# A change to a kernel

A Trainium2 kernel in raw Bass. Each change is traced through the code before it is run; then its result is given, and at the end why.

## The inputs

From the reference program:

~~~python
kernel_name = 'mk_gnn_preln_d2_gnn_r8_20d13c'
~~~

The reference program's inputs, by name, type and shape:

~~~text
x: float32 [1250, 512]
src: int32 [20000]
dst: int32 [20000]
L0_gnn_norm1_g: float32 [512]
L0_gnn_norm1_b: float32 [512]
L0_gnn_norm2_g: float32 [512]
L0_gnn_norm2_b: float32 [512]
L0_gnn_W_conv: float32 [512, 512]
L0_gnn_b_conv: float32 [512]
L0_gnn_Wq: float32 [512, 512]
L0_gnn_Wk: float32 [512, 512]
L0_gnn_Wv: float32 [512, 512]
L0_gnn_Wo: float32 [512, 512]
L0_gnn_proj: float32 [256, 64]
L1_gnn_eps: float32 []
L1_gnn_W1: float32 [512, 1024]
L1_gnn_b1: float32 [1024]
L1_gnn_g1: float32 [1024]
L1_gnn_be1: float32 [1024]
L1_gnn_W2: float32 [1024, 512]
L1_gnn_b2: float32 [512]
L1_gnn_g2: float32 [512]
L1_gnn_be2: float32 [512]
~~~

## The kernel

This version passes the check below. Parts that the changes do not touch are left out, as marked.

~~~python
from contextlib import ExitStack
import concourse.bass as bass
from concourse import mybir
F32 = mybir.dt.float32
F32R = mybir.dt.float32r
F16 = mybir.dt.float16
F8 = mybir.dt.float8e4
I32 = mybir.dt.int32
U8 = mybir.dt.uint8
ALU = mybir.AluOpType
ACT = mybir.ActivationFunctionType
AX = mybir.AxisListType
P = 128
KIB = 1024
N, D, HID, E = 1250, 512, 1024, 20000
HEADS, DH, M, MAXN = 8, 64, 256, 256
LN_EPS = BN_EPS = 1e-5
KEPS = 1e-6
T = 10
L = N // T
FB = D // P
# ... lines 22 to 25 left out
Q = 4
W = 50
NW = N // W
# ... lines 29 to 39 left out
NPAR = sum(n for _, n in PARAMS)
PAR0 = {}
# ... lines 42 to 53 stand in the diff
        if c + 1 < NC:
            out += [("A", f, c + 1) for f in range(FB)]
        out += [("C", f, c) for f in range(FB)]
    return out
# ... lines 58 to 63 stand in the diff
        place[name] = (bank, used[bank])
# ... lines 65 to 72 stand in the diff
        take(f"B{f}{c}", n)
    for i in range(T):
# ... lines 75 to 91 left out
PLACE = plan_banks()
W1_AT = (3, 7)
OUT_TILES = [(0, 4), (4, 8), (8, 10)]
class Own:
    def __init__(self, eng, sem):
        self.eng, self.sem, self.n = eng, sem, 0
    def mark(self, ins):
        self.n += 1
        ins.then_inc(self.sem, 1)
        return self.n
    def after(self, n):
        self.eng.wait_ge(self.sem, n)
    def step(self, ins):
        self.after(self.mark(ins))
def gnn_kernel(nc, x, src, dst, params, eps, w_conv, wq, wk, wv, wo, proj, w1, w2, out):
    with ExitStack() as ctx:
        sems = {}
        def sem(name):
            if name not in sems:
                sems[name] = ctx.enter_context(nc.semaphore(name))
            return sems[name]
        def place(name, shape, dt, kib):
            pad = nc.sbuf_tensor(name + "_at", [P, int(kib * KIB)], U8)
            pad.__enter__()
            it = nc.sbuf_tensor(name, shape, dt)
            t = it.__enter__()
            it.__exit__(None, None, None)
            pad.__exit__(None, None, None)
            return t
# ... lines 121 to 124 left out
        ident = place("ident", [P, P], F32, 4.5)
# ... lines 126 to 147 left out
        bn_t = place("bn_t", [P, HB], F32, 87.125)
# ... lines 149 to 155 stand in the diff
        nbq = place("nbq", [P, HEADS, 2], F32, 87.5625)
        qmax = place("qmax", [P, HEADS, 2], F32, 87.625)
        zden = place("zden", [P, 2, 4], F32, 87.6875)
        diag = place("diag", [P, 2, HEADS, 2], F32, 87.75)
# ... lines 160 to 162 left out
        hh = place("hh", [L, T, D], F16, 45)
        hl = place("hl", [L, T, D], F16, 55)
        hT = place("hT", [P, FB, N], F32, 65)
        S = place("S", [CH, P, NCH + G], F16, 88)
        ring = place("ring", [CH, G, CODES], F16, 130)
        tqk = place("tqk", [P, 2, FB, MAXN], F32, 138)
        sq = place("sq", [P, 2, FB, MAXN], F32, 146)
        wA = place("wA", [P, FB, D], F32, 154)
        wB = place("wB", [P, FB, D], F32, 162)
        vaug = place("vaug", [P, 2, HEADS, DH + 1], F32, 170)
        attn = place("attn", [P, 2, D], F32, 174.25)
# ... lines 174 to 183 stand in the diff
        kf = place("kf", [P, 4, 2, M], F32, 182.25)
        qf = place("qf", [P, 2, 2, M], F32, 190.25)
        qfT = place("qfT", [P, 2, 2, MAXN], F32, 194.25)
        kv = place("kv", [P, HEADS, 2, DH + 1], F32, 198.25)
        projT = place("projT", [P, M], F32, 203.25)
# ... lines 189 to 199 left out
        wc_hi = place("wc_hi", [P, FB, D], F32R, 182.25)
        wc_lo = place("wc_lo", [P, FB, D], F32R, 190.25)
# ... lines 202 to 216 left out
        full = [sem(f"full{i}") for i in range(8)]
        free = [sem(f"free{i}") for i in range(8)]
        def open_group(eng, name):
            bank, turn = PLACE[name]
            if turn:
                eng.wait_ge(free[bank], turn)
            return banks[bank]
        def close_group(ins, name):
            ins.then_inc(full[PLACE[name][0]], 1)
        def read_group(eng, name):
            bank, turn = PLACE[name]
            eng.wait_ge(full[bank], turn + 1)
# ... lines 229 to 234 stand in the diff
        out_t = out.rearrange("(t l) d -> l t d", l=L)
# ... lines 236 to 241 stand in the diff
        def _(sp):
            for a, d in enumerate((dst_t, src_t)):
                sp.dma_start(edge[:, a, 0, :], d[0:P, :]).then_inc(sem("d_edge"), 16)
# ... lines 245 to 261 stand in the diff
                sp.dma_start(x1[:, 5 * half:5 * half + 5, :],
                             x_t[5 * half:5 * half + 5].rearrange("t l d -> l t d")).then_inc(sem(f"d_x1{half}"), 16)
            sp.wait_ge(full[PLACE["C32"][0]], PLACE["C32"][1] + 1)
            sp.dma_start(w1_s[:], w_t(w1)[:, 0:2, :]).then_inc(sem("d_w1"), 16)
            sp.wait_ge(sem("s_w1"), 1)
            sp.dma_start(w1_s[:], w_t(w1)[:, 2:4, :]).then_inc(sem("d_w1"), 16)
            sp.wait_ge(sem("s_w1"), 2)
            for f in range(FB):
                if f == 1:
                    sp.wait_ge(sem("s_x1h"), T)
                    sp.wait_ge(sem("s_hlb"), T)
                    sp.wait_ge(full[PLACE["g9"][0]], PLACE["g9"][1] + 1)
                if f == 2:
                    sp.wait_ge(full[PLACE["Z72"][0]], PLACE["Z72"][1] + 1)
                sp.dma_start(w2_s[f][:], w_t(w2)[:, :, f * P:(f + 1) * P]).then_inc(sem(f"d_w2{f}"), 16)
            for f in range(FB - 1):
                sp.wait_ge(sem("s_out"), 3 * (f + 1))
                sp.dma_start(out_t[:, :, f * P:(f + 1) * P], x1[:, :, f * P:(f + 1) * P])\
                  .then_inc(sem("d_out"), 16)
            for j, (t0, t1) in enumerate(OUT_TILES):
                sp.wait_ge(sem("s_out"), 3 * (FB - 1) + j + 1)
                sp.dma_start(out_t[:, t0:t1, (FB - 1) * P:], x1[:, t0:t1, (FB - 1) * P:]).then_inc(sem("d_out"), 16)
            sp.wait_ge(sem("d_out"), 16 * (FB - 1 + len(OUT_TILES)))
        @block.gpsimd
        def _(pool):
# ... lines 287 to 309 left out
            pool.memset(half2[0:DH, 0:1], 0.5).then_inc(c, 1)
            pool.wait_ge(c, NCONST - 1)
            pool.memset(half2[DH:P, 1:2], 0.5).then_inc(c, 1)
            pool.wait_ge(c, NCONST)
            pool.memset(vaug[:, :, :, DH:], 1.0).then_inc(sem("s_vones"), 1)
# ... lines 315 to 317 left out
            def row_scales(i, n, done):
# ... lines 319 to 321 left out
                pool.tensor_scalar(b, ln_tmp[:, 1, i:i + n], -1.0, None, ALU.mult).then_inc(done, 1)
            def batch_scales(k, n, g, b, done):
# ... lines 324 to 327 left out
                pool.tensor_tensor(t, b, bn_tmp[:, 0, k:k + n], ALU.subtract).then_inc(done, 1)
            def low_rows(i):
                pool.wait_ge(sem("s_hh"), i + 1)
                pool.tensor_tensor(hl[:, i, :], hring[:, i % HR, :], hh[:, i, :], ALU.subtract)\
                    .then_inc(sem("s_hl"), 1)
# ... lines 333 to 369 stand in the diff
                    c0, w = COLS[ci]
# ... lines 371 to 377 left out
            def add_rows(i):
                pool.wait_ge(sem("s_hb"), i + 1)
                pool.wait_ge(sem("s_hhb"), i + 1)
                pool.tensor_tensor(x1[:, i, :], x1[:, i, :], hring1[:, i % 3, :], ALU.add).then_inc(sem("s_x1h"), 1)
# ... lines 382 to 408 left out
            for f in range(FB):
                pool.wait_ge(sem("s_mvu"), f + 1)
# ... lines 411 to 416 stand in the diff
            for a in range(2):
                act.dma_start(proj_d[:, :, a * DH:(a + 1) * DH], proj.rearrange("(a p) d -> p a d", p=P))\
                   .then_inc(sem("d_par"), 16)
            act.dma_start(eps_col[:], eps.broadcast_to([P, 1])).then_inc(sem("d_par"), 16)
            def copy(o, i, scale=1.0):
                return act.activation(o, i, ACT.Copy, scale=scale)
            def rows_T(i):
# ... lines 424 to 429 stand in the diff
                if i >= HR:
                    act.wait_ge(sem("s_hl"), i - HR + 1)
# ... lines 432 to 439 stand in the diff
                    rows_T(int(name[2]))
                elif name == "PT":
# ... lines 442 to 444 left out
                elif name[0] == "V":
                    nt = int(name[1])
# ... lines 447 to 449 left out
                elif name in ("Q0", "Q1", "K0", "K1"):
                    a, f = "QK".index(name[0]), 2 * int(name[1])
# ... lines 452 to 507 stand in the diff
                    c0, w = COLS[ci]
                    act.wait_ge(sem("s_agf"), n + 1)
                    copy(agg_hi[:, f, c0:c0 + w], aggf[:, n % 4, 0:w]).then_inc(sem("s_agh"), 1)
# ... lines 511 to 521 left out
            for i in range(T):
                act.wait_ge(sem("s_rsb"), i + 1)
                if i >= 3:
                    act.wait_ge(sem("s_x1h"), i - 2)
                    act.wait_ge(sem("s_hlb"), i - 2)
                    act.wait_ge(full[7], PLACE[f"g{i - 3}"][1] + 1)
                act.activation(hring1[:, i % 3, :], x1[:, i, :], ACT.Relu,
                               bias=ln_b[:, i:i + 1], scale=ln_s[:, i:i + 1]).then_inc(sem("s_hb"), 1)
                act.activation(hh[:, i, :], x1[:, i, :], ACT.Relu,
                               bias=ln_b[:, i:i + 1], scale=ln_s[:, i:i + 1]).then_inc(sem("s_hhb"), 1)
# ... lines 532 to 581 left out
            def u_norm(f):
# ... lines 583 to 585 left out
                for t0, t1 in OUT_TILES:
                    act.activation(orr[:, f % 2, t0 * L:t1 * L], ur[:, f % 2, t0 * L:t1 * L], ACT.Relu,
                                   bias=bn_t[:, f:f + 1], scale=bn_s[:, f:f + 1]).then_inc(sem("s_o"), 1)
# ... lines 589 to 599 left out
        def _(dve):
# ... lines 601 to 612 left out
            def row_stats(i):
                dve.wait_ge(sem(f"d_x{i // 2}"), 16)
                own.step(dve.bn_stats(st_row[:, i % 2, :], x_tile(i)))
# ... lines 616 to 623 stand in the diff
            n_slo = dve.tensor_copy(slo[:, 0:NCH], ps[0:CH, NCH:2 * NCH])
            free_group(n_slo, "codes")
# ... lines 626 to 630 left out
            dve.wait_ge(free[PLACE["ranges"][0]], PLACE["ranges"][1] + 1)
# ... lines 632 to 638 left out
            dve.sem_inc(sem("s_ranges"), 1)
            dve.tensor_tensor(rng_f[:, 3:4], rng_f[:, 2:3], rng_f[:, 1:2], ALU.subtract).then_inc(sem("s_span"), 1)
# ... lines 641 to 643 left out
            dve.wait_ge(free[PLACE["codes"][0]], PLACE["codes"][1] + 1)
# ... lines 645 to 648 left out
                free_group(dve.tensor_reduce(most[:], ps[0:1, 0:NW], AX.X, ALU.max), "SPAN")
            def attention(name):
                if name == "SPAN":
                    span()
                elif name == "DG":
                    ps = read_group(dve, name)
# ... lines 655 to 674 stand in the diff
                    z = zden[:, :, :].rearrange("p a (h n) -> p a h n", h=2)
                    own.step(dve.tensor_scalar(z[:, 0], ps[:, :, :, DH], KEPS, None, ALU.add))
                    own.step(dve.reciprocal(z[:, 1], z[:, 0]))
                    for h in range(2):
                        o = attn[:, :, (2 * g + h) * DH:(2 * g + h + 1) * DH]
                        zz = zden[:, 1, 2 * h:2 * h + 2].unsqueeze(2).broadcast_to([P, 2, DH])
                        ins = dve.tensor_tensor(o, ps[:, h, :, 0:DH], zz, ALU.mult)
                    free_group(ins, name)
# ... lines 683 to 689 stand in the diff
                    n_deg[0] = own.mark(dve.reciprocal(rdb[:, c0:c0 + w], rdb[:, c0:c0 + w]))
                    dve.sem_inc(free[PLACE[name][0]], 1)
                elif name[:2] == "WO":
# ... lines 693 to 703 left out
                    dve.sem_inc(free[PLACE[name][0]], 1)
# ... lines 705 to 716 left out
            def low_counts(t):
                if t == 1:
                    dve.wait_ge(sem("s_atlo0"), 1)
                with dve.If_lt(big_r, span_r):
                    if t < 1:
                        dve.wait_ge(sem("s_atlo0"), 1)
                    dve.wait_ge(sem("s_at"), t + 1)
# ... lines 724 to 732 stand in the diff
                dve.reg_add(need_r, hi_r, G - 1)
# ... lines 734 to 741 left out
                with dve.Fori(lo, hi, G) as i:
                    for j in range(G):
                        if j % Q == 0:
                            dve.reg_add(taken, taken, Q)
                            dve.wait_ge(sem("s_slot"), dve.snap(taken, min_val=Q, max_val=1 << 20))
                        ins = dve.tensor_scalar(ring[:, j, :], iota_code[0:CH], code[:, bass.ds(i + j, 1)],
                                                float(-CODES * t), ALU.subtract, ALU.is_equal)
                        if j % Q == Q - 1:
                            ins.then_inc(sem("s_hot"), 1)
# ... lines 751 to 757 stand in the diff
                    if not 0 <= n < FB * NC:
                        continue
                    f, ci = divmod(n, NC)
                    if n == 0:
                        for i in range(T):
                            dve.wait_ge(free[PLACE[f"hT{i}"][0]], PLACE[f"hT{i}"][1] + 1)
                    c0, w = COLS[ci]
                    own.mark(feature_stats(f, ci, hT[:, f, c0:c0 + w]))
                if t == STATS_AT + FB * NC // 2:
                    own.after(own.n)
                    for f in range(FB):
# ... lines 769 to 780 stand in the diff
            n = 0
            def finish_agg():
                f, ci, k, mark = pend.pop(0)
# ... lines 784 to 787 left out
                dve.scalar_tensor_tensor(aggf[:, k % 4, 0:w], indb[:, c0:c0 + w], bn_t[:, f:f + 1],
                                         tmpr[:, k % 2, 0:w], ALU.mult, ALU.add).then_inc(sem("s_agf"), 1)
            for kind, f, ci in CONV:
                c0, w = COLS[ci]
                name = f"{kind}{f}{ci}"
                if kind == "A":
# ... lines 794 to 796 left out
                    mark = own.mark(dve.scalar_tensor_tensor(tmpr[:, n % 2, 0:w], ps[:, 0:w], bn_s[:, f:f + 1],
# ... lines 798 to 801 left out
                    dve.sem_inc(free[PLACE[name][0]], 1)
# ... lines 803 to 858 left out
            def z_stats(b, ci):
                c0, w = COLS[ci]
                bank, turn = PLACE[f"Z{b}{ci}"]
# ... lines 862 to 897 left out
            for f in range(FB):
                for ci in range(NC):
                    c0, w = COLS[ci]
                    bank, turn = PLACE[f"U{f}{ci}"]
# ... lines 902 to 912 left out
        def _(pe):
            def mm(o, l, r, start, stop):
                return pe.matmul(o, l, r, start=start, stop=stop, skip_group_check=True)
# ... lines 916 to 930 left out
            def turn_rows(i, rows, slots, h_done, name):
# ... lines 932 to 935 left out
                close_group(ins, name)
            hT_ready = [False]
# ... lines 938 to 943 stand in the diff
                    close_group(mm(open_group(pe, name)[0:1, 0:NW], rng_f[:, 3:4], ident[0:NW, 0:NW], True, True), name)
# ... lines 945 to 952 left out
                if name == "PT":
                    pe.wait_ge(sem("d_par"), 64)
                    ps = open_group(pe, name)
                    for a in range(2):
                        pe.transpose(ps[:, a * P:(a + 1) * P], proj_d[:, a, :], ident[:])
# ... lines 958 to 969 stand in the diff
                        f = 2 * int(name[1]) + j
# ... lines 971 to 973 left out
                elif name[0] == "D" and name != "DG":
# ... lines 975 to 981 stand in the diff
                    ps = open_group(pe, name)
                    ins = accumulate([(ps[:, 0:w], [(ones16[0:L, :], AT[:, k, c0:c0 + w]) for k in range(T)],
                                       [(ones16[0:L, :], ATlo[:, k, c0:c0 + w]) for k in range(T)])])[0]
                elif name == "DG":
# ... lines 986 to 988 left out
                    for a in range(2):
                        for f in range(FB):
                            for n in range(2):
# ... lines 992 to 1006 stand in the diff
                        h = 2 * g + j
                        for m in range(2):
                            for n in range(2):
# ... lines 1010 to 1026 stand in the diff
                        for n in range(2):
                            for m in range(2):
                                ins = mm(ps[:, j, n, :], qfT[:, h % 2, m, n * P:(n + 1) * P], kv[:, h, m, :],
                                         m == 0, m == 1)
                elif name[:2] == "AT":
                    nt = int(name[2])
                    released("O3")
                    ps = open_group(pe, name)
# ... lines 1035 to 1048 stand in the diff
                for ps, pairs, _ in groups:
                    mm(ps, *pairs[0], True, False)
# ... lines 1051 to 1067 left out
            pe.sem_inc(sem("s_slot"), G)
            rest_r = pe.alloc_register("further_chunks_pe")
            def count_body(ps, i, opens):
                for j in range(G):
# ... lines 1072 to 1074 left out
                    ins = mm(ps[:, 0:CODES], S[:, :, bass.ds(i + j, 1)].rearrange("e l c -> e (l c)"),
                             ring[:, j, :], opens and j == 0, False)
# ... lines 1077 to 1087 stand in the diff
                with pe.If_lt(rest_r, hi_r):
                    with pe.Fori(pe.snap(rest_r, min_val=G, max_val=NCH), hi, G) as i:
# ... lines 1090 to 1102 stand in the diff
                n = 0
                for k in ks:
# ... lines 1105 to 1118 left out
            for kind, f, ci in CONV:
# ... lines 1120 to 1124 left out
                else:
                    pe.wait_ge(sem("s_wc"), 1)
# ... lines 1127 to 1216 left out
def kernel(**inputs):
# ... lines 1218 to 1221 left out
    def get(name):
        return _np.ascontiguousarray(inputs[name])
    p0, p1 = "L0_gnn_", "L1_gnn_"
# ... lines 1225 to 1240 left out
~~~

## The check

Each version is built for the chip and then run in the instruction-level simulator with its race detector on. The run must end, and the outputs must be finite and agree with the reference within bounds. A version can fail by a data race, a semaphore race, a deadlock, NaN or inf, wrong values, a read of memory that it has not written, or a refusal by the build. The simulator fills memory that was never written with NaN and refuses most reads of bytes that still belong to an earlier tile. The race detector takes semaphore waits and drains, with what follows from them, as order. Queue order serves between TensorE's matmuls and transposes, except in the row-tile case below; on another engine it does not order a compute instruction's write after an earlier compute instruction's read, whatever the distance. It also counts as data races, when nothing orders them, two engines on one PSUM bank and 32-partition quadrant, reads included; two matmuls from different row tiles of one tiling mode into one bank and quadrant; and two Pool instructions in which different Q7 cores both read or both write the same 16 partitions, the cores being counted from each operand's start partition. A wait on an engine's compute instruction covers its earlier compute instructions. Most reads of SBUF or PSUM bytes last written under another tensor's name are refused, padding included.

## Change 1, to the kernel above

~~~diff
--- before.py
+++ after.py
@@ -42,12 +42,11 @@
 for _n, _k in PARAMS:
     PAR0[_n] = sum(k for _, k in PARAMS[:len(PAR0)])
 SLOTS = [s.split() for s in (
-    "hT0 hT1 SPAN", "hT2 hT3 PT", "hT4 hT5 V0", "hT6 hT7 V1", "hT8 hT9 K0", "K1", "Q0", "Q1 UK0", "UK1 DG", "UK2 UK3",
-    "UQ0 UQ1", "KV0 KV1", "QT0 QT1", "UK4 UK5", "UK6 UK7 UQ2", "O0 UQ3", "KV2 KV3 QT2", "QT3 UQ4", "O1 UQ5",
-    "QT4 UQ6", "QT5 UQ7", "O2", "QT6 QT7 D0", "O3 D1", "AT0 AT1", "D2", "WO0 WO1", "")]
-STATS_AT = 4
-ATT = [name for slot in SLOTS for name in slot]
-assert len(SLOTS) >= NW
+    "hT0 hT1 hT2 K0 K1", "PT Q0", "Q1 hT3", "SPAN UK0 hT4 hT5", "DG hT6 hT7", "hT8 hT9 V0 MX0", "UQ0", "V1 QT0",
+    "KV0 UK1", "UQ1", "MX1 O0", "QT1", "KV1 UK2", "UQ2", "MX2 O1", "QT2", "KV2 UK3", "UQ3", "MX3 O2",
+    "QT3", "KV3 D0", "O3", "D1", "AT0 AT1", "WO0 WO1", "D2")]
+STATS_AT = 10
+assert len(SLOTS) == NW + 1
 def conv_order():
     out = [("A", f, 0) for f in range(FB)]
     for c in range(NC):
@@ -58,6 +57,8 @@
 CONV = conv_order()
 A1_FIRST = [(f, c) for f in (0, 1) for c in range(NC)]
 A1_REST = [(f, c) for c in range(NC) for f in (2, 3)]
+PAIR_BANKS = {f"UK{g}": (2, 3) for g in range(4)} | {f"{u}{g}": (4, 5) for g in range(4) for u in ("UQ", "QT")}
+LONE_BANKS = {"SPAN": 5, "DG": 4, "K0": 2, "K1": 3, "Q0": 4, "Q1": 5, "WO0": 2, "WO1": 3, "AT0": 4, "AT1": 5, "D0": 2, "D1": 3, "D2": 2}
 def plan_banks():
     place, used = {}, [0] * 8
     def take(name, bank):
@@ -65,8 +66,15 @@
         used[bank] += 1
     take("codes", 2)
     take("ranges", 3)
-    for n, name in enumerate(ATT):
-        take(name, 2 + n % 6)
+    single = 0
+    for slot in SLOTS:
+        for name in slot:
+            if name in PAIR_BANKS:
+                for bank in PAIR_BANKS[name]:
+                    take(f"{name}.{bank % 2}", bank)
+            else:
+                take(name, LONE_BANKS.get(name, 6 + single % 2))
+                single += name not in LONE_BANKS
     for n, (kind, f, c) in enumerate(CONV):
         take(f"{kind}{f}{c}", n % 8)
     for n, (f, c) in enumerate(A1_FIRST):
@@ -149,7 +157,6 @@
         ln_tmp = place("ln_tmp", [L, 2, T], F32, 87.15625)
         ln_s = place("ln_s", [L, T], F32, 87.25)
         ln_b = place("ln_b", [L, T], F32, 87.3125)
-        kmax = place("kmax", [P, HEADS, 2], F32, 87.375)
         kmax1 = place("kmax1", [P, HEADS], F32, 87.4375)
         kmaxall = place("kmaxall", [P, HEADS], F32, 87.46875)
         nbk = place("nbk", [P, HEADS, 2], F32, 87.5)
@@ -174,10 +181,9 @@
         attnT = place("attnT", [P, FB, MAXN], F32, 178.25)
         HR = 7
         hring = place("hring", [L, HR, D], F32, 182.25)
-        x_in = place("x_in", [L, 8, D], F32, 138)
-        x_in2 = place("x_in2", [L, 2, D], F32, 174.25)
+        x_in = [place(f"x_in{n}", [L, 2, D], F32, at) for n, at in enumerate((174.25, 178.25, 198.5))]
         def x_tile(i):
-            return x_in[:, i, :] if i < 8 else x_in2[:, i - 8, :]
+            return x_in[i // 2 % 3][:, i % 2, :]
         edge = place("edge", [P, 2, 2, CH], I32, 196.25)
         quo = place("quo", [P, 2, 2, CH], I32, 198.25)
         code_r = place("code_r", [P, 3, 2, CH], F32, 200.25)
@@ -229,6 +235,9 @@
             return banks[bank]
         def free_group(ins, name):
             ins.then_inc(free[PLACE[name][0]], 1)
+        def heads_of(name):
+            g = int(name[2])
+            return 2 * g, 2 * g + 1
         def pcol(name, k=0, n=1):
             return par[:, PAR0[name] + k:PAR0[name] + k + n]
         x_t = x.rearrange("(t l) d -> t l d", l=L)
@@ -236,6 +245,10 @@
         dst_t, src_t = (a.rearrange("(c e) -> c e", e=CH) for a in (dst, src))
         def w_t(w):
             return w.rearrange("(k p) n -> p k n", p=P)
+        def load_x(eng, pair):
+            i = 2 * pair
+            eng.dma_start(x_in[pair % 3][:], x_t[i:i + 2].rearrange("t l d -> l t d"))\
+               .then_inc(sem(f"d_x{pair}"), 16)
         NCONST = 14
         block = ctx.enter_context(nc.Block())
         @block.sync
@@ -245,17 +258,20 @@
             sp.wait_ge(sem("s_epad"), 1)
             for a, d in enumerate((dst_t, src_t)):
                 sp.dma_start(edge[0:NCH - P, a, 1, :], d[P:NCH, :]).then_inc(sem("d_edge"), 16)
-            for i in range(0, T, 2):
-                sp.dma_start(x_in[:, i:i + 2, :] if i < 8 else x_in2[:], x_t[i:i + 2].rearrange("t l d -> l t d"))\
-                  .then_inc(sem(f"d_x{i // 2}"), 16)
-            sp.dma_start(wA[:], w_t(wv)).then_inc(sem("d_wA"), 16)
             sp.dma_start(wB[:], w_t(wk)).then_inc(sem("d_wB"), 16)
+            sp.wait_ge(full[PLACE["codes"][0]], PLACE["codes"][1] + 1)
+            load_x(sp, 2)
+            sp.dma_start(wA[:], w_t(wq)).then_inc(sem("d_wA"), 16)
+            sp.wait_ge(sem("s_hh"), 2)
+            load_x(sp, 3)
+            sp.wait_ge(sem("s_hh"), 4)
+            load_x(sp, 4)
+            sp.wait_ge(full[PLACE["K1"][0]], PLACE["K1"][1] + 1)
+            sp.dma_start(wB[:], w_t(wv)).then_inc(sem("d_wB"), 16)
+            sp.wait_ge(full[PLACE["Q1"][0]], PLACE["Q1"][1] + 1)
+            sp.dma_start(wA[:], w_t(wo)).then_inc(sem("d_wA"), 16)
             sp.wait_ge(full[PLACE["V1"][0]], PLACE["V1"][1] + 1)
-            sp.dma_start(wA[:], w_t(wq)).then_inc(sem("d_wA"), 16)
-            sp.wait_ge(full[PLACE["K1"][0]], PLACE["K1"][1] + 1)
-            sp.dma_start(wB[:], w_t(wo)).then_inc(sem("d_wB"), 16)
-            sp.wait_ge(full[PLACE["Q1"][0]], PLACE["Q1"][1] + 1)
-            sp.dma_start(wA[:], w_t(w_conv)).then_inc(sem("d_wA"), 16)
+            sp.dma_start(wB[:], w_t(w_conv)).then_inc(sem("d_wB"), 16)
             sp.wait_ge(full[PLACE["WO1"][0]], PLACE["WO1"][1] + 1)
             sp.wait_ge(sem("s_wc"), 1)
             for half in range(2):
@@ -333,37 +349,29 @@
             for pair in range(T // 2):
                 pool.wait_ge(sem("s_mv"), pair + 1)
                 row_scales(2 * pair, 2, sem("s_rs"))
-                if pair == 0:
+                if pair == 1:
                     pool.memset(ATlo_all[:].bitcast(I32), 0).then_inc(sem("s_atlo0"), 1)
                 if pair:
                     low_rows(2 * pair - 2)
                     low_rows(2 * pair - 1)
             low_rows(T - 2)
             low_rows(T - 1)
-            for slot in range(len(SLOTS) + 1):
-                for name in (SLOTS[slot - 1] if slot else []):
-                    if name in ("UK3", "UK7"):
-                        h0 = 0 if name == "UK3" else 4
-                        pool.wait_ge(sem("s_kmax"), 1 + h0 // 4)
-                        own.step(pool.partition_all_reduce(kmaxall[:, h0:h0 + 4], kmax1[:, h0:h0 + 4], P,
-                                                           bass.bass_isa.ReduceOp.max))
-                        b = nbk[:, h0:h0 + 4, :]
-                        own.step(pool.tensor_tensor(b, diag[:, 1, h0:h0 + 4, :],
-                                                    kmaxall[:, h0:h0 + 4].unsqueeze(2).broadcast_to([P, 4, 2]), ALU.add))
-                        pool.tensor_scalar(b, b, -1.0, None, ALU.mult).then_inc(sem("s_nbk"), 1)
-                        for h in range(h0, h0 + 4):
-                            pool.wait_ge(free[PLACE[f"UK{h}"][0]], PLACE[f"UK{h}"][1] + 1)
+            for slot in SLOTS:
+                for name in slot:
+                    if name[:2] == "MX":
+                        for h in heads_of(name):
+                            pool.wait_ge(sem("s_ek"), h + 1)
                             pool.tensor_scalar(kf[:, h % 4], kf[:, h % 4], 1.0 / 16, KEPS, ALU.mult, ALU.add)\
                                 .then_inc(sem("s_kf"), 1)
                     if name[:2] == "UQ":
-                        h = int(name[2])
-                        pool.wait_ge(free[PLACE[name][0]], PLACE[name][1] + 1)
-                        pool.tensor_scalar(qf[:, h % 2], qf[:, h % 2], 1.0 / 16, KEPS, ALU.mult, ALU.add)\
-                            .then_inc(sem("s_qf"), 1)
+                        for h in heads_of(name):
+                            pool.wait_ge(sem("s_eq"), h + 1)
+                            pool.tensor_scalar(qf[:, h % 2], qf[:, h % 2], 1.0 / 16, KEPS, ALU.mult, ALU.add)\
+                                .then_inc(sem("s_qf"), 1)
             pool.wait_ge(sem("s_mv1"), 1)
             batch_scales(0, FB, pcol("n1g", 0, FB), pcol("n1b", 0, FB), sem("s_bn1"))
             pool.wait_ge(sem("s_wch"), 1)
-            pool.tensor_tensor(wc_lo[:], wA[:], wc_hi[:].bitcast(F32), ALU.subtract).then_inc(sem("s_wc"), 1)
+            pool.tensor_tensor(wc_lo[:], wB[:], wc_hi[:].bitcast(F32), ALU.subtract).then_inc(sem("s_wc"), 1)
             n = 0
             for kind, f, ci in CONV:
                 if kind == "A":
@@ -411,6 +419,8 @@
                 batch_scales(f, 1, pcol("g2", f), pcol("be2", f), sem("s_bnu"))
         @block.scalar
         def _(act):
+            load_x(act, 0)
+            load_x(act, 1)
             act.wait_ge(sem("s_const"), NCONST)
             act.activation(tables[:], half2[:, 0:1], ACT.Copy)
             act.dma_start(par_r[:], params).then_inc(sem("d_par"), 16)
@@ -424,6 +434,9 @@
                 ps = read_group(act, f"hT{i}")
                 free_group(copy(hT[:, :, i * L:(i + 1) * L],
                                 ps[:, 0:FB * L].rearrange("p (f l) -> p f l", f=FB)), f"hT{i}")
+            def rows_high(i):
+                act.activation(hh[:, i, :], x_tile(i), ACT.Relu,
+                               bias=ln_b[:, i:i + 1], scale=ln_s[:, i:i + 1]).then_inc(sem("s_hh"), 1)
             def rows(i):
                 act.wait_ge(sem(f"d_x{i // 2}"), 16)
                 act.wait_ge(sem("s_rs"), i // 2 + 1)
@@ -432,8 +445,6 @@
                     act.wait_ge(full[PLACE[f"hT{i - HR}"][0]], PLACE[f"hT{i - HR}"][1] + 1)
                 act.activation(hring[:, i % HR, :], x_tile(i), ACT.Relu,
                                bias=ln_b[:, i:i + 1], scale=ln_s[:, i:i + 1]).then_inc(sem("s_h"), 1)
-                act.activation(hh[:, i, :], x_tile(i), ACT.Relu,
-                               bias=ln_b[:, i:i + 1], scale=ln_s[:, i:i + 1]).then_inc(sem("s_hh"), 1)
             SCALE = float(DH) ** -0.25
             def attention(name):
                 if name[:2] == "hT":
@@ -452,56 +463,70 @@
                     ps = read_group(act, name)[:].rearrange("p (f n) -> p f n", f=2)
                     copy(tqk[:, a, f:f + 2, :], ps, SCALE).then_inc(sem("s_tqk"), 1)
                     free_group(act.activation(sq[:, a, f:f + 2, :], ps, ACT.Square, scale=SCALE), name)
-                elif name in ("UK3", "UK7"):
-                    h0 = 0 if name == "UK3" else 4
-                    act.wait_ge(sem("s_nbk"), 1 + h0 // 4)
-                    if h0:
-                        act.wait_ge(full[PLACE["KV1"][0]], PLACE["KV1"][1] + 1)
-                    else:
+                elif name[:2] == "MX":
+                    g = int(name[2])
+                    act.wait_ge(sem("s_nbk"), g + 1)
+                    if g == 0:
                         act.wait_ge(sem("s_hl"), T)
-                    for h in range(h0, h0 + 4):
-                        ps = read_group(act, f"UK{h}")
+                        act.wait_ge(full[PLACE["hT9"][0]], PLACE["hT9"][1] + 1)
+                    if g >= 2:
+                        act.wait_ge(full[PLACE[f"KV{g - 2}"][0]], PLACE[f"KV{g - 2}"][1] + 1)
+                    for j, h in enumerate(heads_of(name)):
+                        ps = read_group(act, f"UK{g}.{j}")
                         act.activation(kf[:, h % 4, 0, :], ps[:, 0:M], ACT.Exp, bias=nbk[:, h, 0:1])
-                        free_group(act.activation(kf[:, h % 4, 1, :], ps[:, M:], ACT.Exp, bias=nbk[:, h, 1:2]),
-                                   f"UK{h}")
+                        act.activation(kf[:, h % 4, 1, :], ps[:, M:], ACT.Exp, bias=nbk[:, h, 1:2])\
+                           .then_inc(sem("s_ek"), 1)
+                        act.wait_ge(sem("s_ek"), h + 1)
+                        act.sem_inc(free[PLACE[f"UK{g}.{j}"][0]], 1)
                 elif name[:2] == "UQ":
-                    h = int(name[2])
-                    act.wait_ge(sem("s_nbq"), h + 1)
-                    if h >= 2:
-                        act.wait_ge(full[PLACE[f"QT{h - 2}"][0]], PLACE[f"QT{h - 2}"][1] + 1)
-                    ps = read_group(act, name)
-                    act.activation(qf[:, h % 2, 0, :], ps[:, 0:M], ACT.Exp, bias=nbq[:, h, 0:1])
-                    free_group(act.activation(qf[:, h % 2, 1, :], ps[:, M:], ACT.Exp, bias=nbq[:, h, 1:2]), name)
+                    g = int(name[2])
+                    if g:
+                        act.wait_ge(full[PLACE[f"QT{g - 1}.1"][0]], PLACE[f"QT{g - 1}.1"][1] + 1)
+                    for j, h in enumerate(heads_of(name)):
+                        act.wait_ge(sem("s_nbq"), h + 1)
+                        ps = read_group(act, f"UQ{g}.{j}")
+                        act.activation(qf[:, h % 2, 0, :], ps[:, 0:M], ACT.Exp, bias=nbq[:, h, 0:1])
+                        act.activation(qf[:, h % 2, 1, :], ps[:, M:], ACT.Exp, bias=nbq[:, h, 1:2])\
+                           .then_inc(sem("s_eq"), 1)
+                        act.wait_ge(sem("s_eq"), h + 1)
+                        act.sem_inc(free[PLACE[f"UQ{g}.{j}"][0]], 1)
                 elif name[:2] == "KV":
                     g = int(name[2])
                     ps = read_group(act, name)
                     free_group(copy(kv[:, 2 * g:2 * g + 2], ps[:, 0:4 * (DH + 1)]
                                     .rearrange("p (h m d) -> p h m d", h=2, m=2)), name)
                 elif name[:2] == "QT":
-                    h = int(name[2])
-                    if h >= 2:
-                        o = f"O{(h - 2) // 2}"
-                        act.wait_ge(full[PLACE[o][0]], PLACE[o][1] + 1)
-                    ps = read_group(act, name)
-                    free_group(copy(qfT[:, h % 2], ps[:].rearrange("p (m n) -> p m n", m=2)), name)
+                    g = int(name[2])
+                    if g:
+                        act.wait_ge(full[PLACE[f"O{g - 1}"][0]], PLACE[f"O{g - 1}"][1] + 1)
+                    for j in range(2):
+                        ps = read_group(act, f"{name}.{j}")
+                        free_group(copy(qfT[:, j], ps[:].rearrange("p (m n) -> p m n", m=2)), f"{name}.{j}")
                 elif name[:2] == "AT":
                     nt = int(name[2])
                     ps = read_group(act, name)
                     free_group(copy(attnT[:, :, nt * P:(nt + 1) * P],
                                     ps[:].rearrange("p (f n) -> p f n", f=FB)), name)
+            def rows_of(slot):
+                return [int(name[2]) for name in slot if name[:2] == "hT"]
+            for i in rows_of(SLOTS[0]):
+                rows(i)
             for t in range(len(SLOTS)):
+                for i in rows_of(SLOTS[t + 1]) if t < NW else ():
+                    rows(i)
+                    rows_high(i)
                 for name in SLOTS[t]:
-                    if name[:2] == "hT":
-                        rows(int(name[2]))
-                for name in (SLOTS[t - 1] if t else []):
                     attention(name)
+                    if t == 0 and name == "hT2":
+                        for i in rows_of(SLOTS[0]):
+                            rows_high(i)
                 if t < NW:
                     act.wait_ge(sem("s_win"), t + 1)
                     copy(AT[:, :, t * W:(t + 1) * W],
                          banks[t % 2][0:L, 0:CODES].rearrange("p (a b) -> p a b", a=T)).then_inc(sem("s_at"), 1)
-            act.wait_ge(sem("d_wA"), 48)
+            act.wait_ge(sem("d_wB"), 48)
             act.wait_ge(full[PLACE["O3"][0]], PLACE["O3"][1] + 1)
-            copy(wc_hi[:], wA[:]).then_inc(sem("s_wch"), 1)
+            copy(wc_hi[:], wB[:]).then_inc(sem("s_wch"), 1)
             n = 0
             for kind, f, ci in CONV:
                 if kind == "A":
@@ -616,8 +641,8 @@
                 ins = dve.bn_aggr(mv_row[:, i, :], st_row[:, i % 2, :])
                 if i % 2:
                     ins.then_inc(sem("s_mv"), 1)
-            row_stats(0)
-            row_stats(1)
+            for i in range(4):
+                row_stats(i)
             dve.wait_ge(sem("s_const"), NCONST)
             ps = read_group(dve, "codes")
             own.mark(dve.tensor_copy(code[:, 0:NCH], ps[0:CH, 0:NCH]))
@@ -655,20 +680,26 @@
                     free_group(dve.tensor_copy(diag[:], ps[:, 0:32].rearrange("p (a h n) -> p a h n", a=2, h=HEADS)), name)
                     dve.wait_ge(free[PLACE["DG"][0]], PLACE["DG"][1] + 1)
                 elif name[:2] == "UK":
-                    h = int(name[2])
+                    for j, h in enumerate(heads_of(name)):
+                        ps = read_group(dve, f"{name}.{j}")
+                        own.mark(dve.tensor_reduce(kmax1[:, h:h + 1], ps[:], AX.X, ALU.max))
+                    own.after(own.n)
+                    dve.sem_inc(sem("s_kmax"), 1)
+                elif name[:2] == "MX":
+                    g = int(name[2])
                     ps = read_group(dve, name)
-                    own.mark(dve.tensor_reduce(kmax[:, h, :], ps[:].rearrange("p (n m) -> p n m", n=2), AX.X, ALU.max))
-                    if h % 4 == 3:
-                        own.after(own.n)
-                        own.step(dve.tensor_tensor(kmax1[:, h - 3:h + 1], kmax[:, h - 3:h + 1, 0],
-                                                   kmax[:, h - 3:h + 1, 1], ALU.max))
-                        dve.sem_inc(sem("s_kmax"), 1)
+                    own.step(dve.tensor_reduce(kmaxall[:, 2 * g:2 * g + 2],
+                                               ps[:, 0:2 * P].rearrange("p (h k) -> p h k", h=2), AX.X, ALU.max))
+                    dve.sem_inc(free[PLACE[name][0]], 1)
+                    dve.scalar_tensor_tensor(nbk[:, 2 * g:2 * g + 2, :], diag[:, 1, 2 * g:2 * g + 2, :], -1.0,
+                                             kmaxall[:, 2 * g:2 * g + 2].unsqueeze(2).broadcast_to([P, 2, 2]),
+                                             ALU.mult, ALU.subtract).then_inc(sem("s_nbk"), 1)
                 elif name[:2] == "UQ":
-                    h = int(name[2])
-                    ps = read_group(dve, name)
-                    own.step(dve.tensor_reduce(qmax[:, h, :], ps[:].rearrange("p (n m) -> p n m", n=2), AX.X, ALU.max))
-                    dve.scalar_tensor_tensor(nbq[:, h, :], diag[:, 0, h, :], -1.0, qmax[:, h, :],
-                                             ALU.mult, ALU.subtract).then_inc(sem("s_nbq"), 1)
+                    for j, h in enumerate(heads_of(name)):
+                        ps = read_group(dve, f"{name}.{j}")
+                        own.step(dve.tensor_reduce(qmax[:, h, :], ps[:].rearrange("p (n m) -> p n m", n=2), AX.X, ALU.max))
+                        dve.scalar_tensor_tensor(nbq[:, h, :], diag[:, 0, h, :], -1.0, qmax[:, h, :],
+                                                 ALU.mult, ALU.subtract).then_inc(sem("s_nbq"), 1)
                 elif name[0] == "O":
                     g = int(name[1])
                     ps = read_group(dve, name)[:, 0:4 * (DH + 1)].rearrange("p (h n d) -> p h n d", h=2, n=2)
@@ -683,7 +714,7 @@
                 elif name[0] == "D":
                     c0, w = COLS[int(name[1])]
                     if name == "D0":
-                        dve.wait_ge(full[PLACE["UQ7"][0]], PLACE["UQ7"][1] + 1)
+                        dve.wait_ge(full[PLACE["UQ3.1"][0]], PLACE["UQ3.1"][1] + 1)
                     ps = read_group(dve, name)
                     own.mark(dve.tensor_scalar(indb[:, c0:c0 + w], ps[:, 0:w], 1.0, None, ALU.min))
                     own.step(dve.tensor_scalar(rdb[:, c0:c0 + w], ps[:, 0:w], 1.0, None, ALU.max))
@@ -724,9 +755,9 @@
                     dve.tensor_tensor(ATlo[:, :, t * W:(t + 1) * W],
                                       banks[t % 2][0:L, 0:CODES].rearrange("p (a b) -> p a b", a=T),
                                       AT[:, :, t * W:(t + 1) * W], ALU.subtract, saturate=False)\
-                       .then_inc(sem("s_lo"), 1)
+                       .then_inc(sem(f"s_lo{t % 2}"), 1)
                 with dve.Else():
-                    dve.sem_inc(sem("s_lo"), 1)
+                    dve.sem_inc(sem(f"s_lo{t % 2}"), 1)
             for t in range(NW):
                 dve.load([lo_r, hi_r], ranges[t:t + 1, :])
                 lo, hi = dve.snap(lo_r, min_val=0, max_val=NCH - 1), dve.snap(hi_r, min_val=1, max_val=NCH)
@@ -751,7 +782,7 @@
                 if t:
                     low_counts(t - 1)
                 dve.reg_sub(span_r, hi_r, lo_r)
-                for i in (2 + 2 * t, 3 + 2 * t):
+                for i in {0: (4, 5), 2: (6, 7), 3: (8, 9)}.get(t, ()):
                     if i < T:
                         row_stats(i)
                 for n in (2 * (t - STATS_AT), 2 * (t - STATS_AT) + 1):
@@ -769,12 +800,11 @@
                         own.mark(dve.bn_aggr(mv_f[:, f, :], st_f[:, f].rearrange("p c s -> p (c s)")))
                     own.after(own.n)
                     dve.sem_inc(sem("s_mv1"), 1)
-                for name in (SLOTS[t - 1] if t else []):
+                for name in SLOTS[t]:
                     attention(name)
             low_counts(NW - 1)
-            for slot in SLOTS[NW - 1:]:
-                for name in slot:
-                    attention(name)
+            for name in SLOTS[NW]:
+                attention(name)
             dve.wait_ge(sem("s_bn1"), 1)
             own.after(n_deg[0])
             pend = []
@@ -938,6 +968,9 @@
             def released(name):
                 bank, turn = PLACE[name]
                 pe.wait_ge(free[bank], turn + 1)
+            def low_done(windows):
+                pe.wait_ge(sem("s_lo0"), (windows + 1) // 2)
+                pe.wait_ge(sem("s_lo1"), windows // 2)
             def attention(name):
                 if name == "SPAN":
                     pe.wait_ge(sem("s_span"), 1)
@@ -958,12 +991,12 @@
                     ins = pe.transpose(ps[:, M:M + NPAR], par_r[:], ident[0:NPAR, 0:NPAR])
                 elif name[0] == "V":
                     nt = int(name[1])
-                    pe.wait_ge(sem("d_wA"), 16)
+                    pe.wait_ge(sem("d_wB"), 32)
                     ps = open_group(pe, name)
                     for k in range(FB):
-                        ins = mm(ps[:], hT[:, k, nt * P:(nt + 1) * P], wA[:, k, :], k == 0, k == FB - 1)
+                        ins = mm(ps[:], hT[:, k, nt * P:(nt + 1) * P], wB[:, k, :], k == 0, k == FB - 1)
                 elif name in ("Q0", "Q1", "K0", "K1"):
-                    w, d, n = (wA, "d_wA", 32) if name[0] == "Q" else (wB, "d_wB", 16)
+                    w, d, n = (wA, "d_wA", 16) if name[0] == "Q" else (wB, "d_wB", 16)
                     pe.wait_ge(sem(d), n)
                     ps = open_group(pe, name)
                     for j in range(2):
@@ -975,7 +1008,7 @@
                     c0, w = COLS[int(name[1])]
                     windows = -(-(c0 + w) // W)
                     pe.wait_ge(sem("s_at"), windows)
-                    pe.wait_ge(sem("s_lo"), windows)
+                    low_done(windows)
                     if name == "D0":
                         released("SPAN")
                         pe.load([most_r], most[0:1, 0:1])
@@ -992,15 +1025,27 @@
                                 c = 16 * a + 4 * f + n
                                 ins = mm(ps[:, c:c + 3:2], sq[:, a, f, n * P:(n + 1) * P], half2[:], True, True)
                 elif name[:2] in ("UQ", "UK"):
-                    a, h = "QK".index(name[1]), int(name[2])
-                    released(f"{name[1]}{h // 4}")
+                    a, g = "QK".index(name[1]), int(name[2])
+                    released(f"{name[1]}{g // 2}")
+                    pair = [open_group(pe, f"{name}.{j}") for j in range(2)]
+                    for n in range(2):
+                        for j in range(2):
+                            rows = slice(j * DH, (j + 1) * DH)
+                            ins = mm(pair[j][:, n * M:(n + 1) * M], tqk[rows, a, g, n * P:(n + 1) * P],
+                                     projT[rows, :], True, True)
+                            if n == 1:
+                                close_group(ins, f"{name}.{j}")
+                    return
+                elif name[:2] == "MX":
+                    g = int(name[2])
+                    pe.wait_ge(sem("s_kmax"), g + 1)
                     ps = open_group(pe, name)
-                    p0 = DH * (h % 2)
-                    for n in range(2):
-                        ins = mm(ps[:, n * M:(n + 1) * M], tqk[p0:p0 + DH, a, h // 2, n * P:(n + 1) * P],
-                                 projT[p0:p0 + DH, :], True, True)
+                    for j, h in enumerate(heads_of(name)):
+                        ins = mm(ps[:, j * P:(j + 1) * P], kmax1[:, h:h + 1].broadcast_to([P, P]), ident[:], True, True)
                 elif name[:2] == "KV":
                     g = int(name[2])
+                    released("V0")
+                    released("V1")
                     pe.wait_ge(sem("s_kf"), 2 * g + 2)
                     ps = open_group(pe, name)[:, 0:4 * (DH + 1)].rearrange("p (h m d) -> p h m d", h=2, m=2)
                     for j in range(2):
@@ -1010,17 +1055,19 @@
                                 ins = mm(ps[:, j, m, :], kf[:, h % 4, n, m * P:(m + 1) * P], vaug[:, n, h, :],
                                          n == 0, n == 1)
                 elif name[:2] == "QT":
-                    h = int(name[2])
-                    pe.wait_ge(sem("s_qf"), h + 1)
-                    ps = open_group(pe, name)[:].rearrange("p (m n) -> p m n", m=2)
-                    for m in range(2):
-                        for n in range(2):
-                            ins = pe.transpose(ps[:, m, n * P:(n + 1) * P], qf[:, h % 2, n, m * P:(m + 1) * P], ident[:])
+                    pe.wait_ge(sem("s_qf"), 2 * int(name[2]) + 2)
+                    for j in range(2):
+                        ps = open_group(pe, f"{name}.{j}")[:].rearrange("p (m n) -> p m n", m=2)
+                        for m in range(2):
+                            for n in range(2):
+                                ins = pe.transpose(ps[:, m, n * P:(n + 1) * P], qf[:, j, n, m * P:(m + 1) * P], ident[:])
+                        close_group(ins, f"{name}.{j}")
+                    return
                 elif name[0] == "O":
                     g = int(name[1])
                     released(f"KV{g}")
-                    released(f"QT{2 * g}")
-                    released(f"QT{2 * g + 1}")
+                    released(f"QT{g}.0")
+                    released(f"QT{g}.1")
                     ps = open_group(pe, name)[:, 0:4 * (DH + 1)].rearrange("p (h n d) -> p h n d", h=2, n=2)
                     for j in range(2):
                         h = 2 * g + j
@@ -1035,14 +1082,14 @@
                     for f in range(FB):
                         ins = pe.transpose(ps[:, f * P:(f + 1) * P], attn[:, nt, f * P:(f + 1) * P], ident[:])
                 elif name[:2] == "WO":
-                    pe.wait_ge(sem("d_wB"), 32)
+                    pe.wait_ge(sem("d_wA"), 32)
                     released("AT0")
                     released("AT1")
                     ps = open_group(pe, name)
                     for j in range(2):
                         f = 2 * int(name[2]) + j
                         for k in range(FB):
-                            ins = mm(ps[:, j * MAXN:(j + 1) * MAXN], wB[:, k, f * P:(f + 1) * P], attnT[:, k, :],
+                            ins = mm(ps[:, j * MAXN:(j + 1) * MAXN], wA[:, k, f * P:(f + 1) * P], attnT[:, k, :],
                                      k == 0, k == FB - 1)
                 close_group(ins, name)
             def accumulate(groups):
@@ -1077,11 +1124,13 @@
                     if j % Q == Q - 1:
                         ins.then_inc(sem("s_slot"), Q)
             for t in range(NW):
+                for name in SLOTS[t]:
+                    attention(name)
                 pe.load([lo_r, hi_r], ranges[t:t + 1, :])
                 lo, hi = pe.snap(lo_r, min_val=0, max_val=NCH - 1), pe.snap(hi_r, min_val=1, max_val=NCH)
                 if t >= 2:
                     pe.wait_ge(sem("s_at"), t - 1)
-                    pe.wait_ge(sem("s_lo"), t - 1)
+                    pe.wait_ge(sem(f"s_lo{t % 2}"), t // 2)
                 ps = banks[t % 2]
                 count_body(ps, lo, True)
                 pe.reg_add(rest_r, lo_r, G)
@@ -1090,13 +1139,10 @@
                         count_body(ps, i, False)
                 pe.end_ifs()
                 mm(ps[:, 0:1], ones16[0:CH, :], zeros16[0:CH, 0:1], False, True).then_inc(sem("s_win"), 1)
-                for name in SLOTS[t]:
-                    attention(name)
-            for slot in SLOTS[NW:]:
-                for name in slot:
-                    attention(name)
+            for name in SLOTS[NW]:
+                attention(name)
             pe.wait_ge(sem("s_at"), NW)
-            pe.wait_ge(sem("s_lo"), NW)
+            low_done(NW)
             pe.wait_ge(sem("s_hl"), T)
             def split3(ps, w, wts, acts, ks):
                 (w_hi, w_lo), (x_hi, x_lo) = wts, acts
~~~

### Trace

1. Hunks in order.
   - SLOTS becomes 26 slots and STATS_AT becomes 10.
   - PAIR_BANKS gives UK banks 2/3 and UQ/QT banks 4/5. LONE_BANKS fixes others, and the rest alternate over 6/7.
   - `kmax` goes. `x_in` becomes three 4 KiB buffers at 174.25, 178.25 and 198.5.
   - `heads_of` and `load_x` are new. sp reorders its loads: wB holds wk, wv, w_conv, and wA holds wq, wo.
   - Pool loses the all-reduce and waits on s_ek/s_eq instead of free. `wc_lo` reads wB.
   - ACT loads x pairs 0 and 1 and splits rows/rows_high. MX, UQ and QT become pairs.
   - DVE gets four early row_stats, UK/MX/UQ changes, s_lo0/s_lo1, and attention of slot t in step t.
   - PE gets `low_done`, paired UK/UQ, MX matmuls, QT pairs, and attention before the window.

2. Slot count: 26 strings, NW = 1250/50 = 25, so `assert len(SLOTS) == NW + 1` holds. Statistics run at t = 10..15 for FB*NC = 12 (D0..D2 show three column groups), with aggregation at t = 16. All inside 25.

3. Bank plan by hand.
   - Bank 2: codes t0, K0 t1, UK0.0 t2, UK1.0 t3, UK2.0 t4, UK3.0 t5, D0 t6, WO0 t7, D2 t8.
   - Bank 3: ranges, K1, UK*.1, D1, WO1.
   - Bank 4: Q0 t0, DG t1, UQ0.0 t2, QT0.0 t3, and so on to AT0. Bank 5: Q1, SPAN, UQ0.1, QT0.1, and so on to AT1.
   - Bank 6: hT0, hT2, hT3, hT5, hT7, hT9, MX0, KV0, O0, MX2, KV2, O2, O3. Bank 7: hT1, PT, hT4, hT6, hT8, V0, V1, MX1, KV1, O1, MX3, KV3.
   - `f"{name}.{bank % 2}"` yields .0 for banks 2/4 and .1 for 3/5, matching the `.{j}` readers.

4. Do paired matmuls from row tiles 0-63 and 64-127 meet in one bank? `pair[j]` sends j=0 to bank 2 (4) and j=1 to bank 3 (5). The Trainium skill's PSUM page makes the collision per bank and quadrant, so distinct banks are clean. The close comes at n == 1 on the same row tile as that bank's n == 0, so full covers both writes. The next tenant waits for free.

5. Who reads UK banks?
   - DVE reduces both and does `own.after(own.n)` before s_kmax.
   - PE waits `s_kmax, g + 1` and writes MX. DVE reads MX and increments s_nbk. ACT waits `s_nbk, g + 1` before its Exp.
   - DVE and ACT reads are therefore ordered. Bank 2 is freed by `act.sem_inc` after `act.wait_ge(sem("s_ek"), h + 1)`, a completion wait.
   - For UQ, DVE finishes qmax of head h before s_nbq h+1. ACT on bank 4 can overlap DVE on bank 5, different banks.

6. MX arithmetic: kmax1 column broadcast to [P,P] as stationary times identity gives out[m,n] = kmax1[n] on every m, and the reduction over k gives the head's maximum. `diag * -1 - kmaxall` equals the old negated sum. Only one input of that instruction is a broadcast, both are in SBUF and both start at partition 0. DG is slot 4 and MX0 slot 5, so diag is written; its DVE branch waits for free after the copy.

7. x buffers.
   - Pairs 0 and 3 share 174.25, pairs 1 and 4 share 178.25, and pair 2 has 198.5..202.5.
   - Pair 3 waits s_hh 2: rows_high(1) complete, covering ACT's earlier reads. DVE's statistics precede them through s_mv and s_rs. Pair 4 waits s_hh 4 likewise.
   - vaug is 4160 B from 170, ending at 174.0625, below 174.25.
   - Pair 2 overlaps quo and code_r and waits for codes full, so PE has read its code columns. Whether the ranges work reads code_r later stands in left-out lines.
   - kv (198.25) covers x_in2. Its first write, KV0, follows ACT's MX0 wait `s_hl, T`, which implies s_hh 10.

8. Does the row pipeline cycle?
   - DVE stats: rows 0-3 first, (4,5) at step 0, (6,7) at 2, (8,9) at 3.
   - ACT rows(0..2) need s_rs 2 at most, rows(3) at t=1, rows(4,5) at t=2 with s_mv 3 from DVE step 0, rows(6,7) at t=3 from step 2, rows(8,9) at t=4 from step 3.
   - d_x4 needs s_hh 4 from ACT t=1. Pool's low_rows(0,1) wait for s_hh 2 from ACT t=0 before scaling pair 2, needed only at t=2.
   - rows(7) waits s_hl 1 and hT0 full. No cycle.

9. Slot 0 on PE: K0 waits free[2] (codes, DVE's early copy), and K1 waits ranges, also freed before the loops. hT2 on bank 6 waits ACT's hT0 copy, which follows rows(0..2). K0 needs columns 0..255, inside hT0..hT2. The wait on hT in left-out lines is not judged.

10. Middle trips with attention first.
    - PE slot 5: MX0 waits s_kmax 1 from DVE step 3 and hT9's free from ACT t=5, which needs only window 4.
    - Slot 7: QT0 waits s_qf 2, through ACT's s_eq from DVE step 6. DVE step 6 follows ring work of window 6, already consumed by PE. No cycle.
    - Slot 8: KV0 needs V1 (ACT t=7), s_kf 2 and MX0 freed. UK1 needs UK0 freed at ACT t=5.
    - Slot 9: UQ1 needs QT0 freed. Slot 10: MX1 and O0. Slot 11: QT1 with s_qf 4, and ACT waits O0 full from slot 10.
    - Pool's order MX0, UQ0, UQ1, MX1, UQ2 equals ACT's order.

11. Last trips: KV3 (slot 20) follows MX3 on bank 7, O3 (21) follows O2 on 6, AT0/AT1 need O3 and QT3 freed. WO0 needs D0's bank from DVE step 20, WO1 needs D1's from 22. D2 runs after window 24, and DVE runs `low_counts(NW - 1)` before SLOTS[25].

12. s_lo parity: window 2 waits s_lo0 >= 1, window 3 s_lo1 >= 1, window 24 s_lo0 >= 12. Final `low_done(25)` waits 13 and 12, the exact counts. Up to window 23 same-parity increments are separated by PE's wait for window t-2, which DVE follows through its `s_slot` waits in step t+1; before `low_counts(24)` DVE's own waits in slot 24 (WO0, WO1) cover the earlier increment, so a sequencer increment cannot overtake a datapath one.

13. Reuse of kf, qf, qfT: MX2 waits KV0 full, MX3 KV1. UQg waits QT{g-1}.1. QTg waits O{g-1}. kf and qf over hring: MX0 waits s_hl T and hT9 full. All closed.

14. Weights: K reads wB at 16. wv follows K1 full and is read at 32. w_conv follows V1 full and is read at 48. wA: wq at 16, wo after Q1 full at 32. wc_hi over kf waits O3 full, after KV3. wc_lo over qf/qfT waits s_wch. x1's load waits WO1 full and s_wc, covering reads of wA and wB. D2 now follows WO1 but reads AT, not those weights.

15. Weighing: no fault found on the printed lines. The riskiest new access is pair 2's DMA over quo and code_r, closed as far as shown by `sp.wait_ge(full[PLACE["codes"][0]], ...)`. Next is the pairing of row tiles, closed by separate banks. Remaining doubt lies in hidden placements. The forecast is a pass.

Verdict before the run: it passes the check (chance of passing: 77 in 100).

### Result

The version passed the check. It also gave the right result on a Trainium2 chip.

## Why change 1 passed

A near version failed with a data race:

~~~text
RaceCondition: Single-core race (core 0)
WRITE(tqk) without proper synchronization with prior op READ(x_in) which is Activation instruction #16, but this WRITE is only synchronized with Activation instructions through #13.
Prior Instruction I-557 : ACT Activation out=[dt.float16@hh_set+1024:[[5120, 125], [1, 512]]] in=[dt.float32@x_in_set+1024:[[4096, 125], [1, 512]], dt.float32@ln_b_set+2:[[10, 125], [1, 1]], dt.float32@ln_s_set+2:[[10, 125], [1, 1]], 0] func=ActivationFunctionType.Relu  update:S[s_hh]++1
[cut]
~~~

From that version to this one (the hunks that bear on the fault; 7 others are left out):

~~~diff
--- before.py
+++ after.py
@@ -182,8 +182,7 @@
         HR = 7
         hring = place("hring", [L, HR, D], F32, 182.25)
-        x_in = place("x_in", [L, 8, D], F32, 138)
-        x_in2 = place("x_in2", [L, 2, D], F32, 174.25)
+        x_in = [place(f"x_in{n}", [L, 2, D], F32, at) for n, at in enumerate((174.25, 178.25, 198.5))]
         def x_tile(i):
-            return x_in[:, i, :] if i < 8 else x_in2[:, i - 8, :]
+            return x_in[i // 2 % 3][:, i % 2, :]
         edge = place("edge", [P, 2, 2, CH], I32, 196.25)
         quo = place("quo", [P, 2, 2, CH], I32, 198.25)
@@ -249,5 +248,5 @@
         def load_x(eng, pair):
             i = 2 * pair
-            eng.dma_start(x_in[:, i:i + 2, :] if i < 8 else x_in2[:], x_t[i:i + 2].rearrange("t l d -> l t d"))\
+            eng.dma_start(x_in[pair % 3][:], x_t[i:i + 2].rearrange("t l d -> l t d"))\
                .then_inc(sem(f"d_x{pair}"), 16)
         NCONST = 14
@@ -261,7 +260,10 @@
                 sp.dma_start(edge[0:NCH - P, a, 1, :], d[P:NCH, :]).then_inc(sem("d_edge"), 16)
             sp.dma_start(wB[:], w_t(wk)).then_inc(sem("d_wB"), 16)
+            sp.wait_ge(full[PLACE["codes"][0]], PLACE["codes"][1] + 1)
             load_x(sp, 2)
             sp.dma_start(wA[:], w_t(wq)).then_inc(sem("d_wA"), 16)
+            sp.wait_ge(sem("s_hh"), 2)
             load_x(sp, 3)
+            sp.wait_ge(sem("s_hh"), 4)
             load_x(sp, 4)
             sp.wait_ge(full[PLACE["K1"][0]], PLACE["K1"][1] + 1)
~~~

The place most likely to break is the early K0 in slot 0. Its ACT copy writes `tqk` at 138 just after the delayed `rows_high(0..2)`. The near version kept `x_in` at 138, 8 rows × 2 KiB, ending at 154 and so under `tqk` and `sq`. The message names the read: `hh_set+1024` from `x_in_set+1024` is row 2 (1024 / 512), `rows_high(2)`, Activation #16. The `tqk` write was ordered only through #13. The writer is likely ACT's own K0 `copy(tqk...)`, the only printed writer. By the check's rule, queue order outside TensorE does not order a compute instruction's write after an earlier compute instruction's read.

`x_in = [place(f"x_in{n}", ...)]` at 174.25, 178.25 and 198.5 removes the overlap. With three buffers reused, `sp.wait_ge(sem("s_hh"), 2)` and `4` hold back pairs 3 and 4. The `codes` wait holds pair 2 back from `quo` and `code_r`.

The kernel before the change also had `x_in` at 138, but K0 came in slot 4. There `hh` of rows 0 to 7 was issued ahead of row 9's `hring` write, and a wait on a later ACT instruction covers earlier ones. ACT's `hT9` read likely carried that wait, as the PE side of `turn_rows` is left out.

The trace in hindsight. The forecast was right. Step 7 decided it, by tracing the three `x_in` buffers, their reuse waits and their overlaps. It never compared them with `tqk` or `sq`, though `x_in` and `tqk` were the pair that raced in the near version, so the main risk was closed without being named.

Step 7 is false in "kv (198.25) covers x_in2": `kv` is 4160 bytes and ends at 202.3125, while that buffer ends at 202.5. The ordering it drew still holds.

Step 15 ranks pair 2's DMA over `quo` and `code_r` first. The run found no race there, which settles step 7's doubt about left-out range lines for the simulator. Step 9 left an `hT` wait in hidden lines unjudged; the pass settles that as well. The bank lists in step 3 and the counts 12, 13 and 12 in step 12 recount correctly.

To carry over. When a change moves a consumer earlier and delays reads of a staging buffer, compare that buffer's byte range with every tile the earlier consumer writes, and where they overlap move the buffer or require a completion wait or an explicit drain, even when reader and writer share ACT.
